# Start-up reordering: first-block weight splitting and normalisation in the QKV stage, and the first stack loads of the attention stage

A Trainium2 kernel in raw Bass, reviewed for correctness before it was run.

## The reference

~~~python
import numpy as np
import jax
import jax.numpy as jnp
def _softmax(x, axis=-1):
    return jax.nn.softmax(x, axis=axis)
def _gelu(x):
    return jax.nn.gelu(x, approximate=True)
def _silu(x):
    return jax.nn.silu(x)
def _sigmoid(x):
    return jax.nn.sigmoid(x)
def _layernorm(x, axis=-1, eps=1e-05):
    m = jnp.mean(x, axis=axis, keepdims=True)
    v = jnp.var(x, axis=axis, keepdims=True)
    return (x - m) / jnp.sqrt(v + eps)
def _scatter_add(tgt, idx, src, axis=0):
    return tgt.at[idx].add(src)
def _segment_sum(src, seg, n):
    return jax.ops.segment_sum(src, seg, n)
kernel_name = 'mk_hybrid_d1_jaxref_r4_1c4de5'
def setup_inputs(seed: int=0):
    np.random.seed(seed)
    _w = jnp.asarray
    def _L0_attn_a_setup():
        import jax, jax.numpy as jnp
        import numpy as np
        import math
        D_MODEL = 512
        NUM_HEAD = 16
        HEAD_DIM = D_MODEL // NUM_HEAD
        def _trunc_normal(key, shape, std):
            return jax.random.truncated_normal(key, -3.0, 3.0, shape, dtype=jnp.float32) * std
        key = jax.random.key(seed)
        kx, kp, ko = jax.random.split(key, 3)
        b, s = (4, 512)
        x = jax.random.normal(kx, (b, s, D_MODEL), dtype=jnp.float32)
        sigma_p = math.sqrt(2.0 / (D_MODEL + 3 * D_MODEL))
        w_project = _trunc_normal(kp, (3 * D_MODEL, D_MODEL), sigma_p)
        sigma_o = math.sqrt(2.0 / (D_MODEL + D_MODEL))
        w_out = _trunc_normal(ko, (D_MODEL, D_MODEL), sigma_o)
        return {'x': x, 'w_project': w_project, 'w_out': w_out}
    _L0_attn_a_in = _L0_attn_a_setup()
    def _L0_attn_b_setup():
        import jax, jax.numpy as jnp
        import numpy as np
        B, T, C_EMBD, C_ATT = (16, 256, 512, 512)
        def wkv(time_decay, time_first, k, v):
            w = -jnp.exp(time_decay)
            u = time_first
            Bn, Tn, Cn = k.shape
            def step(carry, kv_t):
                aa, bb, pp = carry
                kt, vt = kv_t
                ww = u + kt
                p = jnp.maximum(pp, ww)
                e1 = jnp.exp(pp - p)
                e2 = jnp.exp(ww - p)
                y = (e1 * aa + e2 * vt) / (e1 * bb + e2)
                ww2 = pp + w
                p2 = jnp.maximum(ww2, kt)
                e1b = jnp.exp(ww2 - p2)
                e2b = jnp.exp(kt - p2)
                new = (e1b * aa + e2b * vt, e1b * bb + e2b, p2)
                return (new, y)
            init = (jnp.zeros((Bn, Cn), k.dtype), jnp.zeros((Bn, Cn), k.dtype), jnp.full((Bn, Cn), -1e+38, k.dtype))
            kT = jnp.swapaxes(k, 0, 1)
            vT = jnp.swapaxes(v, 0, 1)
            _, ys = jax.lax.scan(step, init, (kT, vT))
            return jnp.swapaxes(ys, 0, 1)
        key = jax.random.key(seed)
        ks = jax.random.split(key, 10)
        xav = np.sqrt(2.0 / (C_EMBD + C_ATT))
        inp = {'x': jax.random.normal(ks[0], (B, T, C_EMBD), jnp.float32), 'time_decay': jax.random.normal(ks[1], (C_ATT,), jnp.float32) * 0.02, 'time_first': jax.random.normal(ks[2], (C_ATT,), jnp.float32) * 0.02, 'time_mix_k': jax.random.normal(ks[3], (1, 1, C_EMBD), jnp.float32) * 0.02, 'time_mix_v': jax.random.normal(ks[4], (1, 1, C_EMBD), jnp.float32) * 0.02, 'time_mix_r': jax.random.normal(ks[5], (1, 1, C_EMBD), jnp.float32) * 0.02, 'key_w': jax.random.normal(ks[6], (C_ATT, C_EMBD), jnp.float32) * xav, 'value_w': jax.random.normal(ks[7], (C_ATT, C_EMBD), jnp.float32) * xav, 'receptance_w': jax.random.normal(ks[8], (C_ATT, C_EMBD), jnp.float32) * xav, 'output_w': jax.random.normal(ks[9], (C_EMBD, C_ATT), jnp.float32) * xav}
        return inp
    _L0_attn_b_in = _L0_attn_b_setup()
    def _L0_ffn_setup():
        import jax, jax.numpy as jnp
        import numpy as np
        NUM_EXPERTS = 32
        TOP_K = 6
        N_GROUPS = 4
        N_LIMITED_GROUPS = 2
        key = jax.random.key(seed)
        ks = jax.random.split(key, 8)
        H, M = (512, 352)
        SH = 2 * M
        s = 0.02
        return {'hidden_states': jax.random.normal(ks[0], (4, 512, H), jnp.float32), 'gate_w': jax.random.normal(ks[1], (H, NUM_EXPERTS), jnp.float32) * s, 'w_gate': jax.random.normal(ks[2], (NUM_EXPERTS, H, M), jnp.float32) * s, 'w_up': jax.random.normal(ks[3], (NUM_EXPERTS, H, M), jnp.float32) * s, 'w_down': jax.random.normal(ks[4], (NUM_EXPERTS, M, H), jnp.float32) * s, 'sw_gate': jax.random.normal(ks[5], (H, SH), jnp.float32) * s, 'sw_up': jax.random.normal(ks[6], (H, SH), jnp.float32) * s, 'sw_down': jax.random.normal(ks[7], (SH, H), jnp.float32) * s}
    _L0_ffn_in = _L0_ffn_setup()
    _d = {'L0_attn_a_x': _L0_attn_a_in['x'], 'L0_attn_a_w_project': _L0_attn_a_in['w_project'], 'L0_attn_a_w_out': _L0_attn_a_in['w_out'], 'L0_attn_b_time_decay': _L0_attn_b_in['time_decay'], 'L0_attn_b_time_first': _L0_attn_b_in['time_first'], 'L0_attn_b_time_mix_k': _L0_attn_b_in['time_mix_k'], 'L0_attn_b_time_mix_v': _L0_attn_b_in['time_mix_v'], 'L0_attn_b_time_mix_r': _L0_attn_b_in['time_mix_r'], 'L0_attn_b_key_w': _L0_attn_b_in['key_w'], 'L0_attn_b_value_w': _L0_attn_b_in['value_w'], 'L0_attn_b_receptance_w': _L0_attn_b_in['receptance_w'], 'L0_attn_b_output_w': _L0_attn_b_in['output_w'], 'L0_ffn_gate_w': _L0_ffn_in['gate_w'], 'L0_ffn_w_gate': _L0_ffn_in['w_gate'], 'L0_ffn_w_up': _L0_ffn_in['w_up'], 'L0_ffn_w_down': _L0_ffn_in['w_down'], 'L0_ffn_sw_gate': _L0_ffn_in['sw_gate'], 'L0_ffn_sw_up': _L0_ffn_in['sw_up'], 'L0_ffn_sw_down': _L0_ffn_in['sw_down']}
    _x0 = _d['L0_attn_a_x']
    _d['L0_attn_a_x'] = jax.random.normal(jax.random.fold_in(jax.random.key(seed), 1), (1, 2048, 512), dtype=_x0.dtype)
    del _x0
    return _d
def reference(L0_attn_a_x, L0_attn_a_w_project, L0_attn_a_w_out, L0_attn_b_time_decay, L0_attn_b_time_first, L0_attn_b_time_mix_k, L0_attn_b_time_mix_v, L0_attn_b_time_mix_r, L0_attn_b_key_w, L0_attn_b_value_w, L0_attn_b_receptance_w, L0_attn_b_output_w, L0_ffn_gate_w, L0_ffn_w_gate, L0_ffn_w_up, L0_ffn_w_down, L0_ffn_sw_gate, L0_ffn_sw_up, L0_ffn_sw_down):
    def _L0_attn_a_ref(x, w_project, w_out):
        import jax, jax.numpy as jnp
        import numpy as np
        import math
        D_MODEL = 512
        NUM_HEAD = 16
        HEAD_DIM = D_MODEL // NUM_HEAD
        def _trunc_normal(key, shape, std):
            return jax.random.truncated_normal(key, -3.0, 3.0, shape, dtype=jnp.float32) * std
        b, s, d = x.shape
        qkv = jnp.einsum('bsd,od->bso', x, w_project)
        qkv = qkv.reshape(b, s, 3, NUM_HEAD, HEAD_DIM)
        qkv = jnp.transpose(qkv, (2, 0, 3, 1, 4))
        q, k, v = (qkv[0], qkv[1], qkv[2])
        att = jnp.einsum('bhqd,bhkd->bhqk', q, k) / math.sqrt(HEAD_DIM)
        causal = jnp.triu(jnp.ones((s, s), dtype=bool), k=1)
        att = jnp.where(causal[None, None, :, :], jnp.float32(-1000000000.0), att)
        att = jax.nn.softmax(att, axis=-1)
        out = jnp.einsum('bhqk,bhkd->bhqd', att, v)
        out = jnp.transpose(out, (0, 2, 1, 3)).reshape(b, s, d)
        return jnp.einsum('bsd,od->bso', out, w_out)
    def _L0_attn_b_ref(x, time_decay, time_first, time_mix_k, time_mix_v, time_mix_r, key_w, value_w, receptance_w, output_w):
        import jax, jax.numpy as jnp
        import numpy as np
        B, T, C_EMBD, C_ATT = (16, 256, 512, 512)
        def wkv(time_decay, time_first, k, v):
            w = -jnp.exp(time_decay)
            u = time_first
            Bn, Tn, Cn = k.shape
            def step(carry, kv_t):
                aa, bb, pp = carry
                kt, vt = kv_t
                ww = u + kt
                p = jnp.maximum(pp, ww)
                e1 = jnp.exp(pp - p)
                e2 = jnp.exp(ww - p)
                y = (e1 * aa + e2 * vt) / (e1 * bb + e2)
                ww2 = pp + w
                p2 = jnp.maximum(ww2, kt)
                e1b = jnp.exp(ww2 - p2)
                e2b = jnp.exp(kt - p2)
                new = (e1b * aa + e2b * vt, e1b * bb + e2b, p2)
                return (new, y)
            init = (jnp.zeros((Bn, Cn), k.dtype), jnp.zeros((Bn, Cn), k.dtype), jnp.full((Bn, Cn), -1e+38, k.dtype))
            kT = jnp.swapaxes(k, 0, 1)
            vT = jnp.swapaxes(v, 0, 1)
            _, ys = jax.lax.scan(step, init, (kT, vT))
            return jnp.swapaxes(ys, 0, 1)
        xx = jnp.pad(x, ((0, 0), (1, 0), (0, 0)))[:, :-1]
        xk = x * time_mix_k + xx * (1 - time_mix_k)
        xv = x * time_mix_v + xx * (1 - time_mix_v)
        xr = x * time_mix_r + xx * (1 - time_mix_r)
        k = jnp.einsum('btc,dc->btd', xk, key_w)
        v = jnp.einsum('btc,dc->btd', xv, value_w)
        r = jnp.einsum('btc,dc->btd', xr, receptance_w)
        sr = jax.nn.sigmoid(r)
        rwkv = sr * wkv(time_decay, time_first, k, v)
        return jnp.einsum('btd,cd->btc', rwkv, output_w)
    def _L0_ffn_ref(hidden_states, gate_w, w_gate, w_up, w_down, sw_gate, sw_up, sw_down):
        import jax, jax.numpy as jnp
        import numpy as np
        NUM_EXPERTS = 32
        TOP_K = 6
        N_GROUPS = 4
        N_LIMITED_GROUPS = 2
        B, S, H = hidden_states.shape
        E, K = (NUM_EXPERTS, TOP_K)
        x = hidden_states.reshape(-1, H)
        T = x.shape[0]
        scores = jax.nn.sigmoid(x @ gate_w)
        original_scores = scores
        epg = E // N_GROUPS
        sg = scores.reshape(T, N_GROUPS, epg)
        group_scores = jnp.max(sg, axis=-1)
        _, top_groups = jax.lax.top_k(group_scores, N_LIMITED_GROUPS)
        mask = jnp.ones((T, N_GROUPS), dtype=bool)
        mask = mask.at[jnp.arange(T)[:, None], top_groups].set(False)
        sg = jnp.where(mask[:, :, None], -jnp.inf, sg)
        masked_scores = sg.reshape(T, E)
        _, selected_experts = jax.lax.top_k(masked_scores, K)
        weights = jnp.take_along_axis(original_scores, selected_experts, axis=-1)
        weights = weights / jnp.sum(weights, axis=-1, keepdims=True)
        sel_flat = selected_experts.ravel()
        x_exp = jnp.repeat(x, K, axis=0)
        sort_idx = jnp.argsort(sel_flat)
        xs = x_exp[sort_idx]
        group_sizes = jnp.bincount(sel_flat, length=E).astype(jnp.int32)
        g = jax.lax.ragged_dot(xs, w_gate, group_sizes)
        u = jax.lax.ragged_dot(xs, w_up, group_sizes)
        d = jax.lax.ragged_dot(jax.nn.silu(g) * u, w_down, group_sizes)
        unsort_idx = jnp.argsort(sort_idx)
        out = d[unsort_idx].reshape(T, K, H)
        expert_out = jnp.sum(out * weights[..., None], axis=1)
        shared = jax.nn.silu(x @ sw_gate) * (x @ sw_up) @ sw_down
        return (expert_out + shared).reshape(B, S, H)
    x = L0_attn_a_x
    x = x + _L0_attn_a_ref(_layernorm(x, axis=-1), L0_attn_a_w_project, L0_attn_a_w_out)
    x = x + _L0_ffn_ref(_layernorm(x, axis=-1), L0_ffn_gate_w, L0_ffn_w_gate, L0_ffn_w_up, L0_ffn_w_down, L0_ffn_sw_gate, L0_ffn_sw_up, L0_ffn_sw_down)
    x = x + _L0_attn_b_ref(_layernorm(x, axis=-1), L0_attn_b_time_decay, L0_attn_b_time_first, L0_attn_b_time_mix_k, L0_attn_b_time_mix_v, L0_attn_b_time_mix_r, L0_attn_b_key_w, L0_attn_b_value_w, L0_attn_b_receptance_w, L0_attn_b_output_w)
    x = x + _L0_ffn_ref(_layernorm(x, axis=-1), L0_ffn_gate_w, L0_ffn_w_gate, L0_ffn_w_up, L0_ffn_w_down, L0_ffn_sw_gate, L0_ffn_sw_up, L0_ffn_sw_down)
    return x
_drawn_inputs = setup_inputs
def setup_inputs(seed=0):
    import zlib
    import numpy as np
    out = dict(_drawn_inputs(seed))
    spreads = {}
    factors = {'L0_attn_b_time_decay': 8.0,
     'L0_attn_b_time_first': 23.168,
     'L0_attn_b_time_mix_k': 8.0,
     'L0_attn_b_time_mix_v': 7.621,
     'L0_attn_b_time_mix_r': 8.0}
    for name, (base, spread) in spreads.items():
        noise = np.random.default_rng([zlib.crc32(name.encode()), seed]).standard_normal(out[name].shape)
        drawn = base * np.exp(spread * noise) if base else spread * noise
        out[name] = jnp.asarray(drawn.astype(out[name].dtype))
    for name, factor in factors.items():
        out[name] = (out[name] * factor).astype(out[name].dtype)
    return out
~~~

## The kernel before

This version passed the check below.

Parts that the change does not touch are left out, as marked.

~~~python
import math
from contextlib import ExitStack
import numpy as np
import concourse.bass as bass
from concourse import mybir
F32 = mybir.dt.float32
F32R = mybir.dt.float32r
BF16 = mybir.dt.bfloat16
I32 = mybir.dt.int32
U32 = mybir.dt.uint32
ALU = mybir.AluOpType
ACT = mybir.ActivationFunctionType
AX = mybir.AxisListType
P = 128
T = 2048
D = 512
KD = D // P
NT = T // P
BT = 4
NB = NT // BT
BW = BT * P
NH = 16
HD = D // NH
EPS = 1e-5
MASKED = -1e30
LOWEST = -3e38
# ... lines 27 to 37 left out
class Kernel:
    def __init__(self, nc):
        self.nc, self.sems = nc, []
    def sem(self, name):
        self.sems.append(self.nc.alloc_semaphore(name=name))
# ... lines 43 to 47 left out
    def dram(self, name, shape, dt=F32):
        return self.nc.dram_tensor(name, shape, dt, kind="Internal").ap()
def rows(ap):
    return ap.rearrange("(t p) d -> p t d", p=P)
class Norm:
    def __init__(self, k, name, scope, n_blocks=NB):
        nc = k.nc
        self.stats = scope.enter_context(nc.sbuf_tensor(f"{name}_stats", [P, n_blocks, BT, 6], F32))
        self.mean_var = scope.enter_context(nc.sbuf_tensor(f"{name}_mean_var", [P, n_blocks, BT, 2], F32))
        self.var = scope.enter_context(nc.sbuf_tensor(f"{name}_var", [P, n_blocks, BT], F32))
        self.std = scope.enter_context(nc.sbuf_tensor(f"{name}_std", [P, n_blocks, BT], F32))
        self.r0 = scope.enter_context(nc.sbuf_tensor(f"{name}_r0", [P, n_blocks, BT], F32))
        self.half = scope.enter_context(nc.sbuf_tensor(f"{name}_half", [P, n_blocks, BT], F32))
        self.rstd = scope.enter_context(nc.sbuf_tensor(f"{name}_rstd", [P, n_blocks, BT], F32))
# ... lines 62 to 93 left out
def stage_qkv(k, x, wqkv, ident, values, qk_hi, qk_lo):
    nc = k.nc
    with ExitStack() as s:
        def sb(name, shape, dt=F32):
            return s.enter_context(nc.sbuf_tensor(name, shape, dt))
        NS = 4
# ... lines 100 to 108 left out
        p_turn = s.enter_context(nc.psum_tensor("a_p_turn", [P, 2, BW], F32))
        p_mm = s.enter_context(nc.psum_tensor("a_p_mm", [P, 4, BW], F32))
# ... lines 111 to 117 left out
        turned = k.sem("a_turned")
        xT_hi_ready, xT_lo_ready = k.sem("a_xT_hi_ready"), k.sem("a_xT_lo_ready")
        w_hi_ready, w_lo_ready = k.sem("a_w_hi_ready"), k.sem("a_w_lo_ready")
        product = k.sem("a_product")
        hi_ready = k.sem("a_hi_ready")
        lo_ready = k.sem("a_lo_ready")
        v_ready = k.sem("a_v_ready")
        stored = [k.sem(f"a_stored{i}") for i in range(NS)]
        NQK = 2 * D // P
        PER = NQK + BT
        TURN_AT = 4
        x_rows = rows(x)
        part = lambda i: slice(i * D, (i + 1) * D)
        with nc.Block() as block:
            @block.sync
            def _(sp):
                for t in range(BT):
                    sp.dma_start(x_in[:, t, :], x_rows[:, t, :]).then_inc(x_first[t], 16)
                for i in range(3):
                    sp.dma_start(raw(i), wqkv[:, :, part(i)]).then_inc(w_loaded, 16)
                    sp.wait_ge(w_loaded, 16 * (i + 1))
                for b in range(1, NB):
                    sp.dma_start(x_in[:, b * BT:(b + 1) * BT, :], x_rows[:, b * BT:(b + 1) * BT, :]).then_inc(x_in_sem[b], 16)
                for b in range(NB):
                    for c in range(NQK):
                        n = b * NQK + c
                        sp.wait_ge(hi_ready, n + 1)
                        sp.dma_start(qk_hi[c * P:(c + 1) * P, b * BW:(b + 1) * BW], hi[:, n % NS, :].bitcast(F32)).then_inc(stored[n % NS], 16)
                        sp.wait_ge(lo_ready, n + 1)
                        sp.dma_start(qk_lo[c * P:(c + 1) * P, b * BW:(b + 1) * BW], lo[:, n % NS, :].bitcast(F32)).then_inc(stored[n % NS], 16)
                for i in range(NS):
                    sp.wait_ge(stored[i], 32 * (NB * NQK // NS))
            @block.gpsimd
            def _(pool):
                make_identity(pool, ident, blank, ident_ready)
            @block.scalar
            def _(act):
                def high_rows(b, c):
                    n = b * KD + c
                    act.wait_ge(turned, n + 1)
                    if b >= 2:
                        act.wait_ge(product, (b - 1) * PER)
                    act.activation(xT_hi[:, b % 2, c, :], p_turn[:, n % 2, :], ACT.Copy).then_inc(xT_hi_ready, 1)
                def high_weights(i):
                    act.wait_ge(w_loaded, 16 * (i + 1))
                    act.activation(w_hi[:, :, part(i)], raw(i), ACT.Copy).then_inc(w_hi_ready, 1)
                norm.scalar_root(act, 0)
                for c in range(KD):
                    high_rows(0, c)
                for i in range(3):
                    high_weights(i)
                for b in range(NB):
                    if b + 1 < NB:
                        norm.scalar_root(act, b + 1)
                    for i in range(PER):
                        n = b * PER + i
                        act.wait_ge(product, n + 1)
                        if i < NQK:
                            q = b * NQK + i
                            if q >= NS:
                                act.wait_ge(stored[q % NS], 32 * (q // NS))
                            act.activation(hi[:, q % NS, :], p_mm[:, n % 4, :], ACT.Copy).then_inc(hi_ready, 1)
                        else:
                            t = b * BT + i - NQK
                            act.activation(values[:, t, :], p_mm[:, n % 4, :], ACT.Copy).then_inc(v_ready, 1)
                        if b + 1 < NB and TURN_AT <= i < TURN_AT + KD:
                            high_rows(b + 1, i - TURN_AT)
            @block.vector
            def _(v):
                chain = Chain(v, steps)
                def normalize(b):
                    if b >= 1:
                        v.wait_ge(x_in_sem[b], 16)
                    norm.vector_stats(chain, b, x_in[:, b * BT:(b + 1) * BT, :], x_first if b == 0 else None)
                    norm.vector_rstd(chain, b)
                    for t in range(BT):
                        norm.vector_normalize(v, b, t, x_in[:, b * BT + t, :], x_in[:, b * BT + t, :]).then_inc(normed, 1)
                def low_rows(b, c):
                    n = b * KD + c
                    v.wait_ge(xT_hi_ready, n + 1)
                    v.tensor_tensor(xT_lo[:, b % 2, c, :], p_turn[:, n % 2, :], xT_hi[:, b % 2, c, :].bitcast(F32), ALU.subtract).then_inc(xT_lo_ready, 1)
                def low_weights(i):
                    v.wait_ge(w_hi_ready, i + 1)
                    v.tensor_tensor(w_lo[:, :, part(i)], raw(i), w_hi[:, :, part(i)].bitcast(F32), ALU.subtract).then_inc(w_lo_ready, 1)
                normalize(0)
                for c in range(KD):
                    low_rows(0, c)
                low_weights(0)
                for b in range(NB):
                    if b + 1 < NB:
                        normalize(b + 1)
                    if b == 0:
                        low_weights(1)
                        low_weights(2)
                    for i in range(PER):
                        if i < NQK:
                            q = b * NQK + i
                            v.wait_ge(hi_ready, q + 1)
                            if q >= NS:
                                v.wait_ge(stored[q % NS], 32 * (q // NS))
                            v.tensor_tensor(lo[:, q % NS, :], p_mm[:, (b * PER + i) % 4, :], hi[:, q % NS, :].bitcast(F32), ALU.subtract).then_inc(lo_ready, 1)
                        if b + 1 < NB and TURN_AT <= i < TURN_AT + KD:
                            low_rows(b + 1, i - TURN_AT)
            @block.tensor
            def _(pe):
                def turn(b, c):
                    n = b * KD + c
                    if c == 0:
                        pe.wait_ge(normed, (b + 1) * BT)
                    if n >= 2:
                        pe.wait_ge(xT_lo_ready, n - 1)
                    for t in range(BT):
                        m = pe.transpose(p_turn[:, n % 2, t * P:(t + 1) * P], x_in[:, b * BT + t, c * P:(c + 1) * P], ident)
                    m.then_inc(turned, 1)
                pe.wait_ge(ident_ready, 1)
                for c in range(KD):
                    turn(0, c)
                for b in range(NB):
                    pe.wait_ge(xT_lo_ready, (b + 1) * KD)
                    for i in range(PER):
                        if b == 0 and i * P % D == 0:
                            pe.wait_ge(w_lo_ready, i * P // D + 1)
                        n = b * PER + i
                        if n >= 4:
                            f = n - 4
                            fb, fi = f // PER, f % PER
                            if fi < NQK:
                                pe.wait_ge(lo_ready, fb * NQK + fi + 1)
                            else:
                                pe.wait_ge(v_ready, fb * BT + fi - NQK + 1)
                        parts = [(c, xs, ws) for c in range(KD) for xs, ws in ((xT_hi, w_hi), (xT_lo, w_hi), (xT_hi, w_lo))]
                        for p, (c, xs, ws) in enumerate(parts):
                            if i < NQK:
                                m = pe.matmul(p_mm[:, n % 4, :], ws[:, c, i * P:(i + 1) * P], xs[:, b % 2, c, :],
                                              start=(p == 0), stop=(p == len(parts) - 1))
                            else:
                                t = i - NQK
                                m = pe.matmul(p_mm[:, n % 4, :], xs[:, b % 2, c, t * P:(t + 1) * P], ws[:, c, part(2)],
                                              start=(p == 0), stop=(p == len(parts) - 1))
                        m.then_inc(product, 1)
                        if b + 1 < NB and TURN_AT <= i < TURN_AT + KD:
                            turn(b + 1, i - TURN_AT)
def stage_attention(k, ident, values, qk_hi, qk_lo, shift_rows, heads_out, x, resid, wo):
    nc = k.nc
    SCALE = HD ** -0.5
    NPART = 3 * HD
    NROW = NPART + 2
    HPAIR = 2
    NPAIR = NH // HPAIR
    HV = 2 * HD
    steps = [(j, kt) for j in range(NB) for kt in range((j + 1) * BT)]
    row_steps = [(t, c) for j in range(NB) for t in range(j * BT, (j + 1) * BT) for c in range(j + 1)]
    last_step = [m for m, (j, kt) in enumerate(steps) if kt == (j + 1) * BT - 1]
    NSTEP = len(steps)
    DIAGONAL = [m for m, (j, kt) in enumerate(steps) if kt >= j * BT]
    assert len(row_steps) == NSTEP
    NPROB, NCOL, NRING = 4, 2, 3
    LAG, LEAD = 2, 22
    assert NSTEP % NPROB == 0 and NSTEP % NCOL == 0
    max_at = {(last_step[j] - LEAD) % NSTEP: (j, j < 2) for j in range(NB)}
    shift_at = {m + 1: jn for m, jn in max_at.items()}
    copy_at = {(last_step[j] + LAG) % NSTEP: (j, j == NB - 1) for j in range(NB)}
    turn_at = {m + 2: jp for m, jp in copy_at.items()}
    assert max(shift_at) + 1 < NSTEP and max(turn_at) + 1 < NSTEP
    assert all(m % 2 == 0 for m in shift_at) and all(m % 2 == 1 for m in turn_at)
    fill_order = []
    for m in range(LEAD):
        fill_order += [("row", m, h) for h in range(HPAIR)]
        if m - 1 in last_step:
            fill_order.append(("shift", m, last_step.index(m - 1)))
    pair_order = []
    for m in range(0, NSTEP, 2):
        pair_order += [("row", m, h) for h in range(HPAIR)]
        if m in shift_at:
            pair_order.append(("shift", m, shift_at[m][0]))
        pair_order += [("row", m + 1, h) for h in range(HPAIR)]
        if m + 1 in turn_at:
            pair_order.append(("out", m + 1, turn_at[m + 1][0]))
    pair_order.append(("out", NSTEP, NB - 1))
    fill_at = {(kind, m, x if kind == "row" else 0): at for at, (kind, m, x) in enumerate(fill_order)}
    pair_at = {(kind, m, x if kind == "row" else 0): at for at, (kind, m, x) in enumerate(pair_order)}
    STRIDE = -(-(len(pair_order) - 1) // NRING) * NRING
    with ExitStack() as s:
        def sb(name, shape, dt=F32):
            return s.enter_context(nc.sbuf_tensor(name, shape, dt))
        q_stack = [[sb(f"b_q_stack{i}{h}", [P, T], F32R) for h in range(HPAIR)] for i in range(2)]
        k_stack = [[sb(f"b_k_stack{i}{h}", [P, T], F32R) for h in range(HPAIR)] for i in range(2)]
        v_pair = [sb(f"b_v_pair{i}", [P, NT, HPAIR, HV]) for i in range(2)]
        probs = sb("b_probs", [P, NPROB, HPAIR, BW])
# ... lines 307 to 309 left out
        NMAX = HPAIR * BT
# ... lines 311 to 316 left out
        p_ring = s.enter_context(nc.psum_tensor("b_p_ring", [P, NRING, BW], F32))
        p_cols = s.enter_context(nc.psum_tensor("b_p_cols", [P, NCOL, HPAIR, BW], F32))
        p_out = s.enter_context(nc.psum_tensor("b_p_out", [P, BW], F32))
        blank = k.sem("b_blank")
        const, rows_const = k.sem("b_const_ready"), k.sem("b_rows_const_ready")
        N_CONST, N_ROWS_CONST = 2, 3
        loaded = [k.sem(f"b_stack_loaded{i}") for i in range(2)]
        v_ready = k.sem("b_v_ready")
        masked, mask_order = k.sem("b_masked"), k.sem("b_mask_order")
        stack_free, shift_moved = k.sem("b_stack_free"), k.sem("b_shift_moved")
        rows_ready = k.sem("b_rows_ready")
        rows_free = k.sem("b_rows_free")
        chain_max = k.sem("b_max_steps")
        shift_ready = k.sem("b_shift_ready")
        shift_turned = k.sem("b_shift_turned")
        shift_copied = k.sem("b_shift_copied")
        shift_stored = k.sem("b_shift_stored")
        shift_loaded = k.sem("b_shift_loaded")
        cols_ready = k.sem("b_cols_ready")
        probs_ready = k.sem("b_probs_ready")
        probs_free = k.sem("b_probs_free")
        out_free = k.sem("b_out_free")
        out_turned = k.sem("b_out_turned")
        turned_free = k.sem("b_turned_free")
        recip_ready = k.sem("b_recip_ready")
        first_loaded = [k.sem(f"b_first_loaded{j}") for j in range(NB)]
        x_loaded, wo_loaded = k.sem("b_x_loaded"), k.sem("b_wo_loaded")
        LOADED = HPAIR * 6 * 16
        SHIFTED = HPAIR * 16
        def width(m):
            j, kt = steps[m]
            return BW - max(kt - j * BT, 0) * P
        def all_pairs(eng, pair):
            pair(0, 0, 1)
            with eng.Fori(0, NPAIR // 2 - 1) as r:
                pair(r * 2 + 1, 1, r + 2)
                pair(r * 2 + 2, 0, r + 2)
            pair(NPAIR - 1, 1, None)
        def is_first(n):
            return isinstance(n, int) and n == 0
        def is_last(n):
            return isinstance(n, int) and n == NPAIR - 1
        def skipped(n, kind, m):
            if kind == "out":
                return m == NSTEP and not is_last(n) or m < NSTEP and turn_at[m][1] and is_first(n)
            return is_last(n) and (m + LEAD >= NSTEP if kind == "row" else shift_at[m][1])
        def bank(kind, m, x=0, filling=False):
            return (fill_at if filling else pair_at)[kind, m, x] % NRING
        def load_first(eng, stack, offset, j):
            at = slice(j * BW, (j + 1) * BW)
            for h in range(HPAIR):
                for part in range(3):
                    source = (qk_hi, qk_hi, qk_lo)[part] if offset == 0 else (qk_hi, qk_lo, qk_hi)[part]
                    eng.dma_start(stack[h][part * HD:(part + 1) * HD, at].bitcast(F32), source[offset + h * HD:offset + (h + 1) * HD, at]).then_inc(first_loaded[j], 16)
        with nc.Block() as block:
            @block.gpsimd
            def _(pool):
                chain = Chain(pool, blank)
                pool.memset(shift[:], 0.0).then_inc(rows_const, 1)
                chain.link(pool.memset(zeros_b[:], 0.0))
                pool.affine_select(out=ident_b[:], in_=zeros_b[:], compare_op=ALU.not_equal, fill=1.0,
                                   base=0, pattern=[[-1, P]], channel_multiplier=1).then_inc(rows_const, 1)
                pool.affine_select(out=mask[:], in_=zeros_b[:], compare_op=ALU.is_ge, fill=MASKED,
                                   base=0, pattern=[[-1, P]], channel_multiplier=1).then_inc(rows_const, 1)
                pool.wait_ge(rows_const, N_ROWS_CONST)
                for i in range(2):
                    for h in range(HPAIR):
                        chain.link(pool.memset(k_stack[i][h][NPART:P, :].bitcast(F32), 1.0))
                    chain.link(pool.memset(v_pair[i][:], 0.0))
                for i in range(2):
                    pool.memset(v_pair[i][:, :, :, HD:HD + 1], 1.0).then_inc(const, 1)
                def take_values(n, i):
                    own = values[:, :, bass.ds(n * HPAIR * HD, HPAIR * HD)]
                    pool.tensor_copy(v_pair[i][:, :, :, 0:HD], own.rearrange("p t (h d) -> p t h d", h=HPAIR)).then_inc(v_ready, 1)
                def pair(n, i, next_loads):
                    if is_first(n):
                        take_values(0, 0)
                    for m in DIAGONAL:
                        pool.wait_ge(probs_ready, n * NSTEP + m + 1)
                        pool.sem_inc(mask_order, 1)
                        pool.affine_select(out=probs[:, m % NPROB, :, 0:P], in_=probs[:, m % NPROB, :, 0:P], compare_op=ALU.is_ge, fill=0.0,
                                           base=0, pattern=[[0, HPAIR], [1, P]], channel_multiplier=-1).then_inc(masked, 1)
                        if m == last_step[0] and not is_last(n):
                            if not is_first(n):
                                pool.wait_ge(probs_free, n * NSTEP + NPROB)
                            take_values(n + 1, 1 - i)
                all_pairs(pool, pair)
            @block.sync
            def _(sp):
                def load_stacks(n, i):
                    for h in range(HPAIR):
                        for part, (q, kk) in enumerate(((qk_hi, qk_hi), (qk_hi, qk_lo), (qk_lo, qk_hi))):
                            dst = slice(part * HD, (part + 1) * HD)
                            sp.dma_start(q_stack[i][h][dst, :].bitcast(F32), q[bass.ds(n * HPAIR * HD + h * HD, HD), :]).then_inc(loaded[i], 16)
                            sp.dma_start(k_stack[i][h][dst, :].bitcast(F32), kk[bass.ds(n * HPAIR * HD + h * HD + D, HD), :]).then_inc(loaded[i], 16)
                def move_shift(n, i, j):
                    g = n * NB + j
                    sp.wait_ge(shift_copied, g + 1)
                    sp.dma_start(shift_rows.rearrange("a (t c) -> (a t) c", c=P), shift_t[:]).then_inc(shift_stored, 16)
                    sp.wait_ge(shift_stored, (g + 1) * 16)
                    for h in range(HPAIR):
                        sp.dma_start(q_stack[i][h][NPART:NROW, j * BW:(j + 1) * BW].bitcast(F32), shift_rows[:, h * BW:(h + 1) * BW]).then_inc(shift_loaded, 16)
                    sp.wait_ge(shift_loaded, (g + 1) * SHIFTED)
                    sp.sem_inc(shift_moved, 1)
                def pair(n, i, next_loads):
                    if is_first(n):
                        for j in range(NB):
                            load_first(sp, q_stack[0], 0, j)
                        for j in range(NB):
                            sp.wait_ge(first_loaded[j], LOADED)
                        sp.sem_inc(loaded[0], LOADED)
                        load_stacks(1, 1)
                        move_shift(0, 0, 0)
                        move_shift(0, 0, 1)
                    elif not is_last(n):
                        sp.wait_ge(probs_free, n * NSTEP + NPROB)
                        sp.sem_inc(stack_free, 1)
                        load_stacks(n + 1, 1 - i)
                    else:
                        sp.wait_ge(v_ready, NPAIR)
                        sp.dma_start(values[:, 0:KD, :], wo).then_inc(wo_loaded, 16)
                        for b in range(NB):
                            sp.dma_start(resid[:, place_of(b):place_of(b) + BT, :], rows(x)[:, b * BT:(b + 1) * BT, :]).then_inc(x_loaded, 16)
                    for m in sorted(shift_at):
                        j, ahead = shift_at[m]
                        if not ahead:
                            move_shift(n, i, j)
                        elif not is_last(n):
                            move_shift(n + 1, 1 - i, j)
                all_pairs(sp, pair)
                sp.wait_ge(wo_loaded, 16)
                sp.wait_ge(x_loaded, 16 * NB)
            @block.scalar
            def _(act):
                for j in range(NB):
                    load_first(act, k_stack[0], D, j)
                act.wait_ge(const, N_CONST)
                def copy_shift(n, j, ring):
                    g = n * NB + j
                    act.wait_ge(shift_turned, g + 1)
                    if not (isinstance(n, int) and g == 0):
                        act.wait_ge(shift_stored, g * 16)
                    act.activation(shift_t[:], p_ring[0:2 * NMAX, ring, 0:P], ACT.Copy).then_inc(shift_copied, 1)
                def copy_out(n, j):
                    act.wait_ge(probs_free, n * NSTEP + last_step[j] + 1 + NPROB)
                    act.activation(out_t[:, j % 2, :], p_out[:], ACT.Copy).then_inc(out_free, 1)
                def pair(n, i, next_loads):
                    if is_first(n):
                        for j in range(2):
                            copy_shift(0, j, bank("shift", last_step[j] + 1, filling=True))
                    for m in range(NSTEP):
                        q, w = m % NPROB, width(m)
                        act.wait_ge(cols_ready, n * NSTEP + m + 1)
                        act.wait_ge(probs_free, n * NSTEP + m + 1)
                        act.activation(probs[:, q, :, 0:w], p_cols[:, m % NCOL, :, 0:w], ACT.Exp, scale=SCALE).then_inc(probs_ready, 1)
                        if m in copy_at:
                            j, behind = copy_at[m]
                            if not behind:
                                copy_out(n, j)
                            elif not is_first(n):
                                copy_out(n - 1, j)
                        if m - 1 in shift_at:
                            j, ahead = shift_at[m - 1]
                            if not ahead:
                                copy_shift(n, j, bank("shift", m - 1))
                            elif not is_last(n):
                                copy_shift(n + 1, j, bank("shift", m - 1))
                all_pairs(act, pair)
                copy_out(NPAIR - 1, NB - 1)
            @block.vector
            def _(v):
                v.wait_ge(rows_const, N_ROWS_CONST)
                def reduce_unit(n, m, h, ring):
                    t, c = row_steps[m]
                    u = m * HPAIR + h
                    w = min((t + 1) * P - c * BW, BW)
                    v.wait_ge(rows_ready, n * NSTEP * HPAIR + u + 1)
                    v.tensor_reduce(part_max[:, h, t % BT, c:c + 1], p_ring[:, ring, 0:w], AX.X, ALU.max).then_inc(rows_free, 1)
                def block_shift(n, j):
                    g = n * NB + j
                    v.wait_ge(rows_free, n * NSTEP * HPAIR + (last_step[j] + 1) * HPAIR)
                    v.tensor_reduce(neg_max[:], part_max[:, :, :, 0:j + 1], AX.X, ALU.max, negate=True).then_inc(chain_max, 1)
# ... lines 499 to 538 left out
            def _(pe):
# ... lines 540 to 567 left out
                def rows_unit(n, i, m, h, ring):
# ... lines 569 to 571 left out
                    mm = pe.matmul(p_ring[:, ring, 0:w], q_stack[i][h][0:NPART, t * P:(t + 1) * P],
                                   k_stack[i][h][0:NPART, c * BW:c * BW + w], start=True, stop=not diagonal)
                    if diagonal:
                        mm = pe.matmul(p_ring[:, ring, w - P:w], ident_b[:], mask[:], start=False, stop=True)
# ... lines 576 to 579 left out
                def scores(n, i, m):
# ... lines 581 to 586 left out
                    for h in range(HPAIR):
                        mm = pe.matmul(p_cols[:, m % NCOL, h, 0:BW - d], k_stack[i][h][0:NROW, kt * P:(kt + 1) * P],
                                       q_stack[i][h][0:NROW, j * BW + d:(j + 1) * BW], start=True, stop=True)
                    mm.then_inc(cols_ready, 1)
# ... lines 591 to 655 left out
def stage_attn_out(k, w, ident, heads, resid):
    nc = k.nc
    with ExitStack() as s:
        def sb(name, shape, dt=F32):
            return s.enter_context(nc.sbuf_tensor(name, shape, dt))
# ... lines 661 to 664 left out
        p_turn = s.enter_context(nc.psum_tensor("c_p_turn", [P, 2, KD, P], F32))
        p_mm = s.enter_context(nc.psum_tensor("c_p_mm", [P, 2, D], F32))
# ... lines 667 to 717 left out
E = 32
TOPK = 6
GROUPS = 4
GROUPS_KEPT = 2
EPG = E // GROUPS
M = 352
SM = 2 * M
FULL = SM // P
TAIL = SM - FULL * P
MC = -(-M // P)
MTAIL = M - (MC - 1) * P
MIN_TILES = 2
MAX_TILES = max(MIN_TILES * (E - m) + min(m * (T // P), (T * TOPK + (P - 1) * m) // P) for m in range(E + 1) if m * T >= T * TOPK - MIN_TILES * P * (E - m))
TILES = MAX_TILES
PER_TURN = 6
MAX_TURNS = -(-(MAX_TILES - 2) // PER_TURN)
AHEAD = 4
COLUMNS = 2 + MAX_TURNS * PER_TURN + AHEAD + 1
ROWS = T + P
UP = KD * 2 * M
WORDS = UP + MC * D
PIECE = WORDS // 2
RAW = 2
SPLIT = 3
ORDER = [2, 3, 0, 1]
NROWS = 6
def place_of(b):
    return ORDER.index(b) * BT
class FirstExpert:
    def __init__(self, k, scope, name):
        nc = k.nc
        self.ids_in = scope.enter_context(nc.sbuf_tensor(f"{name}_ids_in", [P, NROWS], I32))
        self.ids_out = scope.enter_context(nc.sbuf_tensor(f"{name}_ids_out", [P, NROWS], I32))
        base = -(-nc.sbuf_base // 32) * 32
        self.bytes = 0
        def at(what, shape, dt, offset):
            size = 4 * math.prod(shape[1:])
            self.bytes = max(self.bytes, offset + size)
            return nc.alloc_sbuf_tensor_at(f"{name}_{what}", shape, dt, offset=base + offset), offset + size
        self.raw, end = at("raw", [P, RAW * WORDS], F32, 0)
        self.hi, end = at("hi", [P, SPLIT * WORDS], F32R, end)
# ... lines 759 to 761 left out
class Dispatch:
    def __init__(self, k, scope, name):
        def sb(what, shape, dt):
            return scope.enter_context(k.nc.sbuf_tensor(f"{name}_{what}", shape, dt))
# ... lines 766 to 773 left out
def stage_router(k, name, ident, resid, source, gate_w, shared_up, shared_down, xn_rows, acc_rows, disp, first, weights):
    nc = k.nc
    NF = FULL + 1
    NG = 2 * FULL + 1
    PER = KD + NG
    with ExitStack() as s:
        def sb(what, shape, dt=F32):
            return s.enter_context(nc.sbuf_tensor(f"{name}_{what}", shape, dt))
# ... lines 782 to 820 left out
        NR = 8
# ... lines 822 to 836 left out
        p_mm = s.enter_context(nc.psum_tensor(f"{name}_p_mm", [P, 4, BW], F32))
        p_down = s.enter_context(nc.psum_tensor(f"{name}_p_down", [P, D], F32))
        p_logits = s.enter_context(nc.psum_tensor(f"{name}_p_logits", [P, NT, E], F32))
        p_count = s.enter_context(nc.psum_tensor(f"{name}_p_count", [P, NT, E], F32))
        p_table = s.enter_context(nc.psum_tensor(f"{name}_p_table", [P, TILES], F32))
        with ExitStack() as early:
            def sb_early(what, shape, dt=F32):
                return early.enter_context(nc.sbuf_tensor(f"{name}_{what}", shape, dt))
# ... lines 845 to 863 left out
        normed, turned, xTf_ready, logits_done, logits_read = sem("normed"), sem("turned"), sem("xTf_ready"), sem("logits_done"), sem("logits_read")
        group_done, xT_hi_ready, xT_lo_ready = sem("group_done"), sem("xT_hi_ready"), sem("xT_lo_ready")
        turned_logits, logits_t_ready = sem("turned_logits"), sem("logits_t_ready")
        resid_loaded = [sem(f"resid_loaded{b}") for b in range(NB)]
# ... lines 868 to 876 left out
        FIRST = [slice(0, PIECE), slice(PIECE, WORDS)]
# ... lines 878 to 887 left out
        N_CONST = 13
        UP_HALF = [slice(0, NF * P), slice(NF * P, NG * P)]
        with nc.Block() as block:
# ... lines 891 to 1038 left out
            def _(v):
                chain = Chain(v, steps)
                def low_rows(i):
                    for c in range(KD):
                        v.wait_ge(xT_hi_ready, i * KD + c + 1)
                        v.tensor_tensor(xT_lo[:, c, :], p_mm[:, (i * PER + c) % 4, :], xT_hi[:, c, :].bitcast(F32), ALU.subtract).then_inc(xT_lo_ready, 1)
                def multiply(i, f):
                    m, q = i * NF + f, i * PER + KD + 2 * f
# ... lines 1047 to 1250 left out
            def _(pe):
# ... lines 1252 to 1271 left out
                def wait_bank(q):
# ... lines 1273 to 1277 left out
                    if r < KD:
                        pe.wait_ge(xT_lo_ready, i * KD + r + 1)
                    elif (r - KD) % 2 == 0 and r < PER - 1:
                        pe.wait_ge(gate_ready, i * NF + (r - KD) // 2 + 1)
# ... lines 1282 to 1293 left out
                def up(i):
                    pe.wait_ge(xT_lo_ready, (i + 1) * KD)
                    for g in range(NG):
                        q = i * PER + KD + g
# ... lines 1298 to 1364 left out
def stage_experts(k, name, ident, weights, xn_rows, acc_rows, disp, first):
    nc = k.nc
    with ExitStack() as s:
        def sb(what, shape, dt=F32):
            return s.enter_context(nc.sbuf_tensor(f"{name}_{what}", shape, dt))
        NY = 3
# ... lines 1371 to 1379 left out
        p_turn = s.enter_context(nc.psum_tensor(f"{name}_p_turn", [P, KD, P], F32))
        p_gate = s.enter_context(nc.psum_tensor(f"{name}_p_gate", [P, 2, BW], F32))
        p_up = s.enter_context(nc.psum_tensor(f"{name}_p_up", [P, 2, BW], F32))
        p_hid = s.enter_context(nc.psum_tensor(f"{name}_p_hid", [P, MC, P], F32))
        p_y = s.enter_context(nc.psum_tensor(f"{name}_p_y", [P, 2, D], F32))
# ... lines 1385 to 1395 left out
        FIRST_PIECES = 3
        LOADS, PART = 4, WORDS // 4
# ... lines 1398 to 1627 left out
NEG = -1e38
def stage_rwkv(k, ident, x_rows, mixes, decay, first, w_kvr, w_out, out_rows):
    nc = k.nc
    K_, V_, R_ = range(3)
    PP_, BB_, AA_ = range(3)
    UNITS = NB * KD
    NV, NY = 3, 4
    with ExitStack() as s:
        def sb(what, shape, dt=F32):
            return s.enter_context(nc.sbuf_tensor(f"r_{what}", shape, dt))
# ... lines 1638 to 1662 left out
        p_turn = s.enter_context(nc.psum_tensor("r_p_turn", [P, BW], F32))
        p_mm = s.enter_context(nc.psum_tensor("r_p_mm", [P, 3, BW], F32))
        p_out = s.enter_context(nc.psum_tensor("r_p_out", [P, BT, D], F32))
# ... lines 1666 to 1680 left out
        with nc.Block() as block:
# ... lines 1682 to 1809 left out
            def _(v):
                chain = Chain(v, steps)
                def normalize(b):
                    norm.vector_rstd(chain, b)
                    for t in range(BT):
# ... lines 1815 to 1877 left out
                v.tensor_scalar(norm.var[:, 0, :], norm.mean_var[:, 0, :, 1], EPS, None, ALU.add).then_inc(norm.var_ready, 1)
                normalize(0)
                v.wait_ge(w_exp, 1)
                v.wait_ge(vec_loaded, 48)
# ... lines 1882 to 1889 left out
                finish_mix(0, R_)
                normalize(1)
                for n in range(UNITS + 2):
                    b, c = n // KD, n % KD
# ... lines 1894 to 1901 left out
                    if n < UNITS:
# ... lines 1903 to 1906 left out
                        if b + 2 < NB and c == 3:
                            normalize(b + 2)
                add_out(NB - 1)
            @block.tensor
# ... lines 1911 to 1986 left out
OPERANDS = ["x", "w_project", "w_attn_out", "gate_w", "shared_up", "shared_down", "expert_weights",
            "mixes", "decay", "first", "w_kvr", "w_rwkv_out"]
def build(nc, x, w_project, w_attn_out, gate_w, shared_up, shared_down, expert_weights,
          mixes, decay, first, w_kvr, w_rwkv_out, out):
    x2, out2 = x.rearrange("b t d -> (b t) d"), out.rearrange("b t d -> (b t) d")
    with ExitStack() as ctx:
# ... lines 1993 to 1995 left out
        ident = ctx.enter_context(nc.sbuf_tensor("ident", [P, P], F32))[:]
        def layer(n, fill, source):
            xn_rows, acc_rows = k.dram(f"xn_rows{n}", [ROWS, D + E]), k.dram(f"acc_rows{n}", [ROWS, D])
            with ExitStack() as s:
                disp = Dispatch(k, s, f"disp{n}")
                first = FirstExpert(k, s, f"first{n}")
                with ExitStack() as r:
                    resid = r.enter_context(nc.sbuf_tensor(f"resid{n}", [P, NT, D], F32))
# ... lines 2004 to 2010 left out
        def attention(resid):
            with ExitStack() as s:
                values = s.enter_context(nc.sbuf_tensor("values", [P, NT, D], F32))
                stage_qkv(k, x2, w_project, ident, values, qk_hi, qk_lo)
                k.end_stage()
                heads = s.enter_context(nc.sbuf_tensor("heads", [P, NT, D], F32))
# ... lines 2017 to 2031 left out
def kernel(**inputs):
# ... lines 2033 to 2047 left out
    for name in OPERANDS:
        arrays[f"in_{name}_dram"] = laid_out[name]
        args.append(nc.dram_tensor(f"in_{name}_dram", laid_out[name].shape, F32, kind="ExternalInput").ap())
    args.append(nc.dram_tensor("out_0_dram", x.shape, F32, kind="ExternalOutput").ap())
# ... lines 2052 to 2055 left out
~~~

## The change

The change shortens the start of the QKV and attention stages. In `stage_qkv` the first weight part is split into high and low words before the turned rows arrive, and TensorE begins its first product as soon as each chunk of `xT_lo` is ready. The normalisation of block 1 and the low split of the third weight part move into the product loop of block 0, so that they no longer delay the first evacuations. In `stage_attention` the first K-stack loads are shared between the scalar and sync queues, and their parts are issued in a different order.

~~~diff
--- before.py
+++ after.py
@@ -161,11 +161,12 @@
                 def high_weights(i):
                     act.wait_ge(w_loaded, 16 * (i + 1))
                     act.activation(w_hi[:, :, part(i)], raw(i), ACT.Copy).then_inc(w_hi_ready, 1)
                 norm.scalar_root(act, 0)
+                high_weights(0)
                 for c in range(KD):
                     high_rows(0, c)
-                for i in range(3):
+                for i in range(1, 3):
                     high_weights(i)
                 for b in range(NB):
                     if b + 1 < NB:
                         norm.scalar_root(act, b + 1)
@@ -199,18 +200,20 @@
                 def low_weights(i):
                     v.wait_ge(w_hi_ready, i + 1)
                     v.tensor_tensor(w_lo[:, :, part(i)], raw(i), w_hi[:, :, part(i)].bitcast(F32), ALU.subtract).then_inc(w_lo_ready, 1)
                 normalize(0)
+                low_weights(0)
                 for c in range(KD):
                     low_rows(0, c)
-                low_weights(0)
+                low_weights(1)
                 for b in range(NB):
-                    if b + 1 < NB:
+                    if b >= 1 and b + 1 < NB:
                         normalize(b + 1)
-                    if b == 0:
-                        low_weights(1)
-                        low_weights(2)
                     for i in range(PER):
+                        if b == 0 and i == TURN_AT - 2:
+                            normalize(1)
+                        if b == 0 and i == TURN_AT:
+                            low_weights(2)
                         if i < NQK:
                             q = b * NQK + i
                             v.wait_ge(hi_ready, q + 1)
                             if q >= NS:
@@ -232,9 +235,10 @@
                 pe.wait_ge(ident_ready, 1)
                 for c in range(KD):
                     turn(0, c)
                 for b in range(NB):
-                    pe.wait_ge(xT_lo_ready, (b + 1) * KD)
+                    if b >= 1:
+                        pe.wait_ge(xT_lo_ready, (b + 1) * KD)
                     for i in range(PER):
                         if b == 0 and i * P % D == 0:
                             pe.wait_ge(w_lo_ready, i * P // D + 1)
                         n = b * PER + i
@@ -246,8 +250,10 @@
                             else:
                                 pe.wait_ge(v_ready, fb * BT + fi - NQK + 1)
                         parts = [(c, xs, ws) for c in range(KD) for xs, ws in ((xT_hi, w_hi), (xT_lo, w_hi), (xT_hi, w_lo))]
                         for p, (c, xs, ws) in enumerate(parts):
+                            if n == 0 and p % 3 == 0:
+                                pe.wait_ge(xT_lo_ready, c + 1)
                             if i < NQK:
                                 m = pe.matmul(p_mm[:, n % 4, :], ws[:, c, i * P:(i + 1) * P], xs[:, b % 2, c, :],
                                               start=(p == 0), stop=(p == len(parts) - 1))
                             else:
@@ -364,9 +370,9 @@
             return (fill_at if filling else pair_at)[kind, m, x] % NRING
         def load_first(eng, stack, offset, j):
             at = slice(j * BW, (j + 1) * BW)
             for h in range(HPAIR):
-                for part in range(3):
+                for part in (0, 1, 2) if offset == 0 else (1, 2, 0):
                     source = (qk_hi, qk_hi, qk_lo)[part] if offset == 0 else (qk_hi, qk_lo, qk_hi)[part]
                     eng.dma_start(stack[h][part * HD:(part + 1) * HD, at].bitcast(F32), source[offset + h * HD:offset + (h + 1) * HD, at]).then_inc(first_loaded[j], 16)
         with nc.Block() as block:
             @block.gpsimd
@@ -421,8 +427,10 @@
                 def pair(n, i, next_loads):
                     if is_first(n):
                         for j in range(NB):
                             load_first(sp, q_stack[0], 0, j)
+                            if j >= 2:
+                                load_first(sp, k_stack[0], D, j)
                         for j in range(NB):
                             sp.wait_ge(first_loaded[j], LOADED)
                         sp.sem_inc(loaded[0], LOADED)
                         load_stacks(1, 1)
@@ -447,9 +455,9 @@
                 sp.wait_ge(wo_loaded, 16)
                 sp.wait_ge(x_loaded, 16 * NB)
             @block.scalar
             def _(act):
-                for j in range(NB):
+                for j in range(2):
                     load_first(act, k_stack[0], D, j)
                 act.wait_ge(const, N_CONST)
                 def copy_shift(n, j, ring):
                     g = n * NB + j
~~~

## The check

The check is the build for the chip, then a run in the instruction-level simulator with its race detector on. The run must end, and the outputs must be finite and agree with the reference within bounds. The ways it can end:

A. it passes
B. a data race: two accesses to the same memory (SBUF, PSUM or DRAM) that nothing orders, a PSUM bank conflict among them
C. a semaphore race: a wait that different increments can meet, or an increment or clear that is not ordered with a wait and can change what the wait sees
D. deadlock or hang: instructions wait on each other for ever, whether the build finds the cycle, the simulator stops, or the run times out
E. NaN or inf turns up in an output or on the way
F. wrong values: finite, but they differ from the reference by more than the check allows
G. a read of memory that was never written or still holds another tile's data, or an access out of bounds
H. the build refuses the kernel: no space, an operand or instruction that the hardware rules do not allow, or a check of the builder such as low-precision accumulation
I. the chip stops the program with an error

## The review, before the run

**Attention loads.** `first_loaded[j]` must reach `LOADED` = 2·6·16 = 192. Each `load_first` call issues 2·3 DMAs of 16, which is 96. For j = 0, 1 the Q half comes from SP and the K half from ACT. For j = 2, 3 both halves come from SP. The total is 192 in every case.

The order `(1, 2, 0)` permutes the same three destinations and keeps `source` indexed by `part`. K rows 0 to 95 stay disjoint from the pool memset of `k_stack[i][h][NPART:P, :]`. Safe.

**Weights.** SP waits on `w_loaded` after each part, so the shared count is unambiguous. `w_hi_ready` and `w_lo_ready` still rise in the order 0, 1, 2. TensorE waits for 1, 2, 3 at i = 0, 4, 8. `low_weights(2)` sits at i = 4, before that trip's `hi_ready` wait, which is early enough for i = 8. Safe by itself.

**First product.** For n = 0, p = 0, 3, 6, 9 wait for `xT_lo_ready` 1 to 4. `low_rows` follows `high_rows`, so this covers `xT_hi` too. Later products of block 0 inherit all four waits, and blocks b >= 1 keep the full wait. Safe.

**`p_turn`.** `turn` waits for `xT_lo_ready` n-1 before reusing a bank. ACT reads the bank before VectorE does, so this covers both readers. Putting `high_weights(0)` and `low_weights(0)` first only needs `w_loaded` 16, which SP supplies without waiting on compute. No cycle in the prologue.

**Block 1 normalisation.** This place deserves the least trust. VectorE used to run `normalize(1)` before the i loop of b = 0. It now runs it at `if b == 0 and i == TURN_AT - 2`, which is i = 2. Trips i = 0 and i = 1 come first, and each executes `v.wait_ge(hi_ready, q + 1)`.

ACT's side was not moved. Its b loop still opens with `norm.scalar_root(act, b + 1)`, so at b = 0 it takes the root for block 1 before any `hi` copy. The body of `scalar_root` is not shown. It must wait for block 1's variance, because VectorE produces `var` and ACT takes its root. `var_ready`, incremented in the RWKV stage right after the EPS add, names that handshake. The earlier version passed a race detector, so the wait must exist.

The trace for b = 0 is as follows.
- ACT finishes `high_weights(1)` and `high_weights(2)`, then waits in `scalar_root(act, 1)` for the second variance.
- VectorE finishes `low_weights(1)`, enters i = 0 and waits for `hi_ready` >= 1. Its `vector_stats` for block 1 lies two trips later.
- `hi_ready` is incremented only by ACT's copy at i = 0, which follows `scalar_root(act, 1)` in ACT's program.
- TensorE completes products n = 0 to 3, then at n = 4 waits for `lo_ready` >= 1, which VectorE has not posted.
- SP issues its x loads and then waits for `hi_ready` >= 1.

ACT needs VectorE's trip i = 2, and VectorE's trip i = 0 needs ACT. No DMA or other engine can increment either semaphore. The counts stand at `product` 4, `hi_ready` 0, `lo_ready` 0, `w_lo_ready` 2. This is the unsatisfiable set of semaphore waits that the Trainium skill's page "Debugging Trainium Hangs" lists first among kernel-level causes. The cycle does not depend on timing.

For b >= 1 both engines still do block b+1's normalisation before their i loops, so only block 0 is out of step.

**Other classes.** No shape, dtype, allocation or arithmetic changes, so a build refusal or a wrong value has little ground. The accesses before the stall are ordered as shown above.

Chances: A 3%, B 2%, C 1%, D 91%, E 0.5%, F 1%, G 0.5%, H 0.5%, I 0.5%.

Forecast: D

## The result

The version deadlocked.

~~~text
DeadlockException: Deadlock detected!
simulate(): machine quiescent with 46 timeline(s) still parked — deadlock:
  core 0 I-1360: parked on SemWait { wait: SyncWait { sync_type: semaphore, id: 96, ant_name: Some("barrier_Pool_Activation_PE_DVE_SP_gather"), wait_mode: sem_ge_imm, wait_value: Some(4), wait_reg: None }, receive_overhead_ns: 8 }
  core 0 I-227: parked on SemWait { wait: SyncWait { sync_type: semaphore, id: 100, ant_name: Some("a_norm_var_ready"), wait_mode: sem_ge_imm, wait_value: Some(2), wait_reg: None }, receive_overhead_ns: 8 }
  core 0 I-229: parked on DeviceAcquire { device: Engine { engine: Activation, component: WAIT_STAGE }, role: OTHER, parts: DeviceParts { mask: 65535, mode: 0 } }
  core 0 I-231: parked on DeviceAcquire { device: Engine { engine: Activation, component: WAIT_STAGE }, role: OTHER, parts: DeviceParts { mask: 65535, mode: 0 } }
  core 0 I-233: parked on DeviceAcquire { device: Engine { engine: Activation, component: WAIT_STAGE }, role: OTHER, parts: DeviceParts { mask: 65535, mode: 0 } }
  core 0 I-235: parked on DeviceAcquire { device: Engine { engine: Activation, component: WAIT_STAGE }, role: OTHER, parts: DeviceParts { mask: 65535, mode: 0 } }
  core 0 I-237: parked on DeviceAcquire { device: Engine { engine: Activation, component: WAIT_STAGE }, role: OTHER, parts: DeviceParts { mask: 65535, mode: 0 } }
  core 0 I-433: parked on SemWait { wait: SyncWait { sync_type: semaphore, id: 121, ant_name: Some("a_hi_ready"), wait_mode: sem_ge_imm, wait_value: Some(1), wait_reg: None }, receive_overhead_ns: 7 }
  core 0 I-435: parked on DeviceAcquire { device: Engine { engine: DVE, component: WAIT_STAGE }, role: OTHER, parts: DeviceParts { mask: 65535, mode: 0 } }
  core 0 I-437: parked on DeviceAcquire { device: Engine { engine: DVE, component: WAIT_STAGE }, role: OTHER, parts: DeviceParts { mask: 65535, mode: 0 } }
  core 0 I-438: parked on DeviceAcquire { device: Engine { engine: DVE, component: WAIT_STAGE }, role: OTHER, parts: DeviceParts { mask: 65535, mode: 0 } }
  core 0 I-439: parked on DeviceAcquire { device: Engine { engine: DVE, component: WAIT_STAGE }, role: OTHER, parts: DeviceParts { mask: 65535, mode: 0 } }
  core 0 I-440: parked on DeviceAcquire { device: Engine { engine: DVE, component: WAIT_STAGE }, role: OTHER, parts: DeviceParts { mask: 65535, mode: 0 } }
  core 0 I-442: parked on DeviceAcquire { device: Engine { engine: DVE, component: WAIT_STAGE }, role: OTHER, parts: DeviceParts { mask: 65535, mode: 0 } }
[cut]
~~~

## The repair

A later version passed the same check. Against the failing version:

~~~diff
--- before.py
+++ after.py
@@ -162,21 +162,23 @@
                     act.wait_ge(w_loaded, 16 * (i + 1))
                     act.activation(w_hi[:, :, part(i)], raw(i), ACT.Copy).then_inc(w_hi_ready, 1)
                 norm.scalar_root(act, 0)
                 high_weights(0)
                 for c in range(KD):
                     high_rows(0, c)
                 for i in range(1, 3):
                     high_weights(i)
                 for b in range(NB):
-                    if b + 1 < NB:
+                    if b >= 1 and b + 1 < NB:
                         norm.scalar_root(act, b + 1)
                     for i in range(PER):
+                        if b == 0 and i == TURN_AT - 2:
+                            norm.scalar_root(act, 1)
                         n = b * PER + i
                         act.wait_ge(product, n + 1)
                         if i < NQK:
                             q = b * NQK + i
                             if q >= NS:
                                 act.wait_ge(stored[q % NS], 32 * (q // NS))
                             act.activation(hi[:, q % NS, :], p_mm[:, n % 4, :], ACT.Copy).then_inc(hi_ready, 1)
                         else:
                             t = b * BT + i - NQK
~~~

## Why

Each of two engines waits for a signal that the other posts later in its own program. The change moved one half of the block 1 normalisation and left the other half where it was.

**VectorE in code order, block 0.** The guard became `if b >= 1 and b + 1 < NB:`, so `normalize(1)` no longer runs before the loop over i. It now runs under `if b == 0 and i == TURN_AT - 2:`, and `TURN_AT = 4` makes that trip i = 2. Trip i = 0 comes first and executes `v.wait_ge(hi_ready, q + 1)` with q = 0, so it needs `hi_ready` >= 1. The second `var_ready` increment belongs to `normalize(1)`, two trips further down.

**ACT in code order, block 0.** After the weight parts, `if b + 1 < NB:` runs `norm.scalar_root(act, b + 1)` with b = 0. The first `hi` copy, which ends in `.then_inc(hi_ready, 1)`, stands below it, in trip i = 0.

In ACT the waiter, `scalar_root`, stands above the poster of `hi_ready`. In VectorE the waiter, `hi_ready` >= 1, stands above the poster of `var_ready`. So ACT waits for VectorE's trip i = 2, and VectorE's trip i = 0 waits for ACT. The printed code has no other increment of `hi_ready`.

The message prints both edges. One instruction is parked on `a_norm_var_ready` with `wait_value: Some(2)`: block 0 gives the first count, and the count of block 1 never comes. Another is parked on `a_hi_ready` with `wait_value: Some(1)`. Five entries parked on `engine: Activation, component: WAIT_STAGE` and six on `engine: DVE, component: WAIT_STAGE` are consistent with work queued behind those two waits.

By the code SP and TensorE then starve. SP reaches `sp.wait_ge(hi_ready, n + 1)`. TensorE fills the four `p_mm` banks and at n = 4 needs `lo_ready` >= 1. Neither can break the cycle. The version before the change had `normalize(1)` and `scalar_root(act, 1)` both ahead of the loop over i, so the two orders matched.

**The repair** makes ACT's order match. Its guard becomes `if b >= 1 and b + 1 < NB:`, which takes the root for block 1 out of the place ahead of the loop. `if b == 0 and i == TURN_AT - 2:` with `norm.scalar_root(act, 1)` puts it back in trip i = 2, ahead of that trip's copy.

ACT now makes the copies for i = 0 and i = 1, so `hi_ready` reaches 2. VectorE passes its first two trips and enters `normalize(1)`. ACT meets it in `scalar_root`, and only afterwards does VectorE ask for `hi_ready` >= 3. Both halves of the repair are needed. The guard alone would leave block 1 without its root, and the added call alone would leave the early wait in place (neither half run alone).

This is a cure: the cycle is gone, and nothing in the check was relaxed. The repair leaves the rest of the change as it was, and the later version passed. The early `high_weights(0)` and `low_weights(0)`, the per-chunk `xT_lo_ready` waits, the moved `low_weights(2)` and the attention loads stand outside the cycle and are kept in the version that passed.

**Not settled.** The semaphore waits carry no engine name, so assigning them to ACT and VectorE rests on the code and on the neighbouring entries. SP also waits for `hi_ready` >= 1, and the text of that entry alone does not say which of the two it is; its place just before the DVE entries points to VectorE. The list is cut after 14 of 46 timelines, so the states of TensorE and SP come from the code alone. The body of `scalar_root` is left out above, and its wait is known only through the message.

## On a chip

It would hang on a chip too, because the cycle lies in program order and semaphore counts and does not depend on timing. The Trainium skill's page "Debugging Trainium Hangs" names an unsatisfiable set of semaphore waits as a cause of kernel hangs, reported after the execution timeout. No chip run is shown.

## The review in hindsight

The review forecast D and named the cycle that the message prints. The deciding step was to ask, after seeing `normalize(1)` move on VectorE, where its partner on ACT stood: "ACT's side was not moved." Ordering each engine's wait against the other's post then closed the cycle.

The body of `scalar_root` was left out, so the review inferred a `var_ready` wait from the data flow and from the earlier version having passed under a race detector. The message confirms that inference with `a_norm_var_ready` and the value 2, the "second variance" of the review.

The stalled counts it gave for `product`, `lo_ready` and `w_lo_ready` follow from the code, but the cut message neither confirms nor contradicts them.

## What to carry to other kernels

A step that passes from one engine to another and back, such as variance, root and reciprocal, has a place in each engine's program. When one engine's part is moved, list the waits it has been moved behind, and check whether the partner engine posts any of them only after its own unmoved part. In a software-pipelined loop, write both engines' first trips side by side, because here only block 0 was out of step and every later block still matched.
